# A change to a kernel

A Trainium2 kernel in Tile. Each change is traced through the code before it is run; then its result is given, and at the end why.

## The inputs

From the reference program:

~~~python
kernel_name = 'mk_decoder_preln_d1_seqx_r4_195fe3'
~~~

The reference program's inputs, by name, type and shape:

~~~text
x: float32 [16, 128, 1024]
ctx_4096: float32 [16, 128, 1024]
L0_attn_Wq: float32 [1024, 1024]
L0_attn_Wk: float32 [1024, 256]
L0_attn_Wv: float32 [1024, 256]
L0_attn_Wo: float32 [1024, 1024]
L0_ffn_W_res: float32 [16, 1024]
L0_ffn_W_pre: float32 [4, 1024]
L0_ffn_W_post: float32 [4, 1024]
L0_ffn_H_res_base: float32 [4, 4]
L0_ffn_H_pre_base: float32 [4]
L0_ffn_H_post_base: float32 [4]
L0_ffn_gate: float32 [1]
L0_ffn_W_branch: float32 [256, 256]
~~~

## The kernel

This version passes the check below.

~~~python
import heapq
import math
from contextlib import ExitStack
import numpy as np
import concourse.bass as bass
import concourse.tile as tile
from concourse import mybir
from concourse._compat import with_exitstack
FP = mybir.dt.float32
FR = mybir.dt.float32r
BF = mybir.dt.bfloat16
AF = mybir.ActivationFunctionType
ALU = mybir.AluOpType
AX = mybir.AxisListType
PSUM = bass.MemoryType.PSUM
DRAM = bass.MemoryType.DRAM
B, L, D = 16, 128, 1024
NK = D // 128
HD, NH, NKV = 32, 32, 8
TG = 4
W = TG * 128
NQKV = D + 2 * NKV * HD
ENDS = [7, 13, 16]
TOPK = 9
ITERS = 50
REFRESH = 7
TAU = 0.1
LN_EPS = 1e-5
RMS_EPS = 1.1920929e-07
PERIOD = 33
T_S, T_MX, T_M, T_ST, T_PT, T_SUM, T_DIV, T_OUT = 0, 3.29, 13.22, 1.0, 2.56, 54.8, 422239.83, 5.08
T_LN, T_X, T_DEL, T_TOP, T_WT, T_X2, T_DLD = 7.24, 5, 0, 9.35, 3.53, 2.3, 1.0
T_Z, T_ZT, T_LT, T_LOG, T_XP, T_XPT = 15, 2.82, 0.76, 8.03, 14.22, 1.18
SKS, MIXS = [45.0, 257.52, 400.81, 8, 8, 8], [11.22, 56.61, 24.78, 4, 4, 4]
NB = dict(mz=2, mx=1, hm=1, z=1, pt=4, xt=3, sv=2, s=2, P=2, qn=1, kept=2, corr=2, wT=2, ch=2, c=3, R=2)
HEAD = [[], [0], [1], [1, 0]]
SPEC = [[0, 0, 0, 0], [1, 1, 1, 1], [1, 1, 1, 1], [1, 1, 1, 1]]
BATCHES = 16
NF, SQ = 2, 0
XPA, YA = 0, 2
NEWT = 1
ACC, RSA = 1, 0
T_FILL, T_SPEC = 39.7, 24.48
REUSE, LNA = 'tile', 11
SKPS = [3, 0, 0, 0, 0, 0]
BIG = 3.0e38
NEG = -1.0e30
FIRST = ["ident", "cos", "sin", "f_c", "f_u"]
SECOND = ["mask", "f_k", "f_w", "g", "ge", "go", "sel"]
def constant_matrices():
    m = {}
    inv = (1.0 / np.float32(500000.0) ** (np.arange(0, HD, 2, dtype=np.float32) / np.float32(HD))).astype(np.float32)
    freqs = (np.arange(L, dtype=np.float32)[:, None] * inv[None]).astype(np.float32)
    m["cos"] = np.repeat(np.cos(freqs).T, 8, 0)
    m["sin"] = np.repeat(np.sin(freqs).T, 8, 0)
    p = np.arange(128)
    m["mask"] = np.where(p[None] > p[:, None], NEG, 0.0)
    m["ident"] = np.eye(128)
    t, f = np.arange(128)[:, None], np.arange(64)[None]
    sign = (-1.0) ** t
    even = 2 * np.pi * ((t * f) % 128) / 128
    odd = 2 * np.pi * ((t * (2 * f + 1)) % 256) / 256
    im = -np.sin(even)
    im[:, :1] = sign
    m["f_k"] = np.concatenate([np.cos(even), im], 1)
    m["f_c"] = m["f_k"].copy()
    m["f_c"][127, 0] += 128
    m["f_w"] = np.concatenate([np.cos(odd), -np.sin(odd)], 1)
    m["f_u"] = m["f_w"].copy()
    m["f_u"][127] -= m["f_w"].sum(0)
    g = np.concatenate([np.cos(even), -np.sin(even)], 1).T * 2 / 128
    g[0], g[64] = 0, sign[:, 0] / 128
    m["g"] = g
    ge = np.concatenate([np.cos(even), np.sin(even)], 1).T / 128
    ge[0], ge[64] = 1 / 256, sign[:, 0] / 256
    m["ge"] = ge
    m["go"] = np.concatenate([np.cos(odd), np.sin(odd)], 1).T / 128
    m["sel"] = (p[:, None] % 32 == p[None]) * 1.0
    return np.ascontiguousarray(np.stack([m[k] for k in FIRST + SECOND], 1).astype(np.float32))
def constant_tokens():
    return np.repeat(np.eye(32, dtype=np.float32), 4, 0)
@with_exitstack
def tile_decoder(ctx: ExitStack, tc, x, cx, wqkv, wo, wlog, base, gate, wb, mats, toks, zero, eye4, out):
    nc = tc.nc
    ACT, DVE, POOL, PE, SP = nc.scalar, nc.vector, nc.gpsimd, nc.tensor, nc.sync
    ACT.preload_act_table_set("natural_log_exp_and_others")
    SPQ = (SP, ACT)[SQ]
    cpool = ctx.enter_context(tc.tile_pool(name="const", bufs=1))
    small = ctx.enter_context(tc.tile_pool(name="small", bufs=3))
    dram = ctx.enter_context(tc.tile_pool(name="dram", bufs=1, space=DRAM))
    ident = cpool.tile([128, 128], FP, name="ident")
    qd = [dram.tile([TG, 2, 4, 2, 128, 128], FP, name=f"qd{g}") for g in range(B // TG)]
    kd = [dram.tile([TG, 2, 2, 128, 128], FP, name=f"kd{g}") for g in range(B // TG)]
    vd = [dram.tile([128, 256], FP, name=f"vd{b}") for b in range(B)]
    sd = dram.tile([B, 2, 2, 128, D], FP, name="sd")
    def rsqrt(v, eps):
        ve = small.tile([128, 1], FP, name="ve")
        DVE.tensor_scalar_add(ve, v, eps)
        r = small.tile([128, 1], FP, name="r")
        ACT.activation(r, ve, AF.Ln)
        r0 = small.tile([128, 1], FP, name="r0")
        ACT.activation(r0, r, AF.Exp, scale=-0.5)
        h = small.tile([128, 1], FP, name="h")
        DVE.tensor_scalar(h, r0, ve, r0, ALU.mult, ALU.mult)
        DVE.tensor_scalar(h, h, -0.5, 1.5, ALU.mult, ALU.add)
        r1 = small.tile([128, 1], FP, name="r1")
        DVE.tensor_scalar_mul(r1, r0, h)
        return r1
    def layernorm(o, i):
        st = small.tile([128, 2, 6], FP, name="st")
        for n in range(2):
            DVE.bn_stats(st[:, n, :], i[:, n * 512 : (n + 1) * 512])
        mv = small.tile([128, 2], FP, name="mv")
        DVE.bn_aggr(mv, st)
        r = rsqrt(mv[:, 1:2], LN_EPS)
        DVE.tensor_scalar(o, i, mv[:, 0:1], r, ALU.subtract, ALU.mult)
        return mv[:, 1:2], r
    def layernorm_act(o, i, sums, norm):
        mean = small.tile([128, 1], FP, name="mean")
        DVE.tensor_scalar(mean, sums[:, 0:1], sums[:, 1:2], -1.0 / D, ALU.add, ALU.mult)
        var = small.tile([128, 1], FP, name="var")
        ACT.activation(o, i, AF.Square, bias=mean, accum_out=var)
        DVE.tensor_scalar_mul(var, var, 1.0 / D)
        r = rsqrt(var, LN_EPS)
        if norm:
            DVE.tensor_scalar_mul(mean, mean, r)
            ACT.activation(o, i, AF.Identity, bias=mean, scale=r)
        else:
            DVE.tensor_scalar(o, i, mean, r, ALU.add, ALU.mult)
        return var, r
    def over(a, n):
        return a.unsqueeze(2).to_broadcast([128, a.shape[1], n])
    def repeat(a, n):
        return a.unsqueeze(1).to_broadcast([128, n, a.shape[1]])
    context = ExitStack()
    p2 = context.enter_context(tc.tile_pool(name="att2", bufs=2, side="right"))
    ps_f = ctx.enter_context(tc.tile_pool(name="ps_f", bufs=3, space=PSUM))
    with ExitStack() as att:
        xp = att.enter_context(tc.tile_pool(name="xs", bufs=2))
        wp = att.enter_context(tc.tile_pool(name="w", bufs=1))
        ps_mm = att.enter_context(tc.tile_pool(name="ps_mm", bufs=5, space=PSUM))
        am = p2.tile([128, len(FIRST) - 1, 128], FP, name="am", bufs=1)
        A = {k: am[:, i, :] for i, k in enumerate(FIRST[1:])}
        wh = wp.tile([128, NK, NQKV], FR, name="wh")
        wl = wp.tile([128, NK, NQKV], FR, name="wl")
        nc.scalar.dma_start(out=ident, in_=mats[:, 0, :])
        nc.scalar.dma_start(out=am, in_=mats[:, 1 : len(FIRST), :])
        def weights(j, n):
            k, c = slice(n * 4, n * 4 + 4), slice(j * 256, (j + 1) * 256)
            raw = p2.tile([128, 4, 256], FP, name="raw", padded_shape=[128, 4, 256])
            (SP, nc.scalar)[n].dma_start(out=raw, in_=wqkv[j, n])
            ACT.copy(wh[:, k, c], raw)
            (DVE, POOL)[n].tensor_sub(wl[:, k, c], raw, wh[:, k, c].bitcast(FP))
        def transposed(b, xh, xl):
            xt = p2.tile([128, D], FP, name="xt")
            SP.dma_start(out=xt, in_=x[b])
            layernorm(xt, xt)
            at = slice(b % TG * 128, (b % TG + 1) * 128)
            for h in range(2):
                tp = ps_f.tile([128, 4, 128], FP, name="ps")
                for k in range(4):
                    PE.transpose(tp[:, k, :], xt[:, (4 * h + k) * 128 : (4 * h + k + 1) * 128], ident)
                ACT.copy(xh[h][:, :, at], tp)
                DVE.tensor_sub(xl[h][:, :, at], tp, xh[h][:, :, at].bitcast(FP))
        def spectra(b):
            cb = p2.tile([128, D], FP, name="raw")
            SP.dma_start(out=cb, in_=cx[b])
            for i, m in enumerate(("f_c", "f_u")):
                re, im = sd[b, i, 0], sd[b, i, 1]
                F = p2.tile([128, D], FP, name="F", bufs=NF)
                for n in range(2):
                    cols = slice(n * 512, (n + 1) * 512)
                    ps = ps_f.tile([128, 512], FP, name="ps")
                    PE.matmul(ps, lhsT=A[m], rhs=cb[:, cols], start=True, stop=True)
                    ACT.copy(F[:, cols], ps)
                SPQ.dma_start(out=re[0:64, :], in_=F[0:64, :])
                o = 1 - i
                if o:
                    SPQ.dma_start(out=re[64:65, :], in_=F[64:65, :])
                SPQ.dma_start(out=re[64 + o : 128, :], in_=F[o:64, :])
                for h in range(2):
                    SPQ.dma_start(out=im[64 * h + o : 64 * h + 64, :], in_=F[64 + o : 128, :])
        four = lambda a: a.rearrange("p (t l) -> p t l", t=TG)
        def rotated(xh, xl, col, d):
            xs = []
            for u in range(2):
                ps = ps_mm.tile([128, W], FP, name="mm")
                c = slice(col + u * 128, col + (u + 1) * 128)
                for k in range(NK):
                    h, r = xh[k // 4][:, k % 4, :], xl[k // 4][:, k % 4, :]
                    PE.matmul(ps, lhsT=wh[:, k, c], rhs=h, start=k == 0, stop=False)
                    PE.matmul(ps, lhsT=wh[:, k, c], rhs=r, start=False, stop=False)
                    PE.matmul(ps, lhsT=wl[:, k, c], rhs=h, start=False, stop=k == NK - 1)
                xs.append(ps)
            co, si = repeat(A["cos"], TG), repeat(A["sin"], TG)
            for u in range(2):
                a = p2.tile([128, W], FP, name="ra")
                DVE.tensor_mul(four(a), four(xs[0]), (co, si)[u])
                b = p2.tile([128, W], FP, name="rb")
                DVE.tensor_mul(four(b), four(xs[1]), (si, co)[u])
                POOL.tensor_tensor(a, a, b, (ALU.subtract, ALU.add)[u])
                hi = p2.tile([128, W], FR, name="hi")
                ACT.copy(hi, a)
                lo = p2.tile([128, W], FR, name="lo")
                POOL.tensor_sub(lo, a, hi.bitcast(FP))
                for i, o in enumerate((hi, lo)):
                    SP.dma_start(out=d[:, i, u].rearrange("b c t -> c b t"), in_=four(o.bitcast(FP)))
        def values(g, xh, xl):
            for t in range(TG):
                ps = ps_mm.tile([128, 256], FP, name="mm", padded_shape=[128, W])
                at = slice(t * 128, (t + 1) * 128)
                for k in range(NK):
                    h, r = xh[k // 4][:, k % 4, at], xl[k // 4][:, k % 4, at]
                    vh, vl = wh[:, k, D + 256 :], wl[:, k, D + 256 :]
                    PE.matmul(ps, lhsT=h, rhs=vh, start=k == 0, stop=False)
                    PE.matmul(ps, lhsT=r, rhs=vh, start=False, stop=False)
                    PE.matmul(ps, lhsT=h, rhs=vl, start=False, stop=k == NK - 1)
                v = p2.tile([128, 256], FP, name="v", bufs=1)
                ACT.copy(v, ps)
                SP.dma_start(out=vd[g * TG + t], in_=v)
        def tokens(g):
            xh = [xp.tile([128, 4, W], FR, name=f"xh{h}") for h in range(2)]
            xl = [xp.tile([128, 4, W], FR, name=f"xl{h}") for h in range(2)]
            for t in range(TG):
                transposed(g * TG + t, xh, xl)
                yield xh, xl
        done = [0]
        def more_spectra(n):
            for _ in range(n):
                if done[0] < B:
                    spectra(done[0])
                    done[0] += 1
        blocks = iter([(j, n) for j in (4, 5, 0, 1, 2, 3) for n in range(2)])
        def more_weights(n):
            for _ in range(n):
                if (j := next(blocks, None)) is not None:
                    weights(*j)
        SP.dma_start(out=sd[:, 0, 1, 0:128:64, :], in_=zero)
        for t, ahead in enumerate(tokens(0)):
            for what in HEAD[t]:
                (more_weights if what else more_spectra)(1)
        for g in range(B // TG):
            xh, xl = ahead
            coming = iter(tokens(g + 1) if g + 1 < B // TG else ())
            more_weights(2)
            rotated(xh, xl, D, kd[g])
            more_weights(2)
            values(g, xh, xl)
            for p in range(4):
                more_weights(2)
                rotated(xh, xl, p * 256, qd[g][:, :, p])
                more_spectra(SPEC[g][p])
                ahead = next(coming, None)
    wp = ctx.enter_context(tc.tile_pool(name="wo", bufs=1, reuse_waits=REUSE))
    q1 = ctx.enter_context(tc.tile_pool(name="seq1", bufs=1, reuse_waits=REUSE))
    q2 = ctx.enter_context(tc.tile_pool(name="seq2", bufs=2, reuse_waits=REUSE))
    q3 = ctx.enter_context(tc.tile_pool(name="seq3", bufs=3, reuse_waits=REUSE))
    late = []
    def q_late():
        if not late:
            more_spectra(B)
            context.close()
            late.append(ctx.enter_context(tc.tile_pool(name="late", bufs=1, side="right", reuse_waits=REUSE)))
        return late[0]
    sk = ctx.enter_context(tc.tile_pool(name="sink", bufs=1, reuse_waits=REUSE))
    ps_sc = ctx.enter_context(tc.tile_pool(name="ps_sc", bufs=2, space=PSUM, reuse_waits=REUSE))
    ps_av = ctx.enter_context(tc.tile_pool(name="ps_av", bufs=1, space=PSUM, reuse_waits=REUSE))
    ps_o = ctx.enter_context(tc.tile_pool(name="ps_o", bufs=1, space=PSUM, reuse_waits=REUSE))
    bm = wp.tile([128, len(SECOND), 128], FP, name="bm")
    M = {k: bm[:, i, :] for i, k in enumerate(SECOND)}
    base_sb = wp.tile([128, 24], FP, name="base_sb")
    gate_sb = wp.tile([128, 1], FP, name="gate_sb")
    toks_sb = wp.tile([128, 32], FP, name="toks_sb")
    eye_sb = wp.tile([128, 16], FP, name="eye_sb")
    wlog_sb = wp.tile([128, NK, 32], FP, name="wlog_sb")
    wb_sb = wp.tile([128, 2, 256], FP, name="wb_sb")
    woh = wp.tile([128, NK, D], FR, name="woh")
    wol = wp.tile([128, NK, D], FR, name="wol")
    identb = wp.tile([128, 128], BF, name="identb")
    maskb = wp.tile([128, 128], BF, name="maskb")
    ones = wp.tile([128, 32], FP, name="ones")
    KS = [wp.tile([98, NKV * 128], FR, name=f"ks{i}") for i in range(2)]
    SP.dma_start(out=bm, in_=mats[:, len(FIRST) :, :])
    nc.scalar.dma_start(out=base_sb, in_=base.partition_broadcast(128))
    nc.scalar.dma_start(out=gate_sb, in_=gate.partition_broadcast(128))
    nc.scalar.dma_start(out=toks_sb, in_=toks)
    nc.scalar.dma_start(out=eye_sb, in_=eye4.partition_broadcast(128))
    nc.scalar.dma_start(out=wlog_sb, in_=wlog.rearrange("(k p) n -> p k n", p=128))
    nc.scalar.dma_start(out=wb_sb, in_=wb.rearrange("(k p) n -> p k n", p=128))
    DVE.tensor_copy(identb, ident)
    DVE.tensor_copy(maskb, M["mask"])
    POOL.memset(ones, 1.0)
    NINTH = [wp.tile([128, 4, 8], FP, name=f"ninth{i}") for i in range(3)]
    for i in range(3):
        POOL.memset(NINTH[i], -BIG)
    turn = [0]
    two = wp.tile([128, 1], FP, name="two")
    POOL.memset(two, 2.0)
    for i in range(2):
        POOL.memset(KS[i][96:98, :].bitcast(FP), 1.0)
    def weights_out(c):
        raw = q2.tile([128, D], FP, name="sv", bufs=NB["sv"], padded_shape=[128, D])
        SP.dma_start(out=raw, in_=wo[c * 128 : (c + 1) * 128, :])
        ACT.copy(woh[:, c, :], raw)
        (DVE, POOL)[c % 2].tensor_sub(wol[:, c, :], raw, woh[:, c, :].bitcast(FP))
    sg = wp.tile([128, 1], FP, name="sg")
    DVE.tensor_scalar(sg, gate_sb, -1.0, 87.0, ALU.mult, ALU.min)
    ACT.activation(sg, sg, AF.Exp)
    DVE.tensor_scalar_add(sg, sg, 1.0)
    sig = wp.tile([128, 1], FP, name="sig")
    DVE.reciprocal(sig, sg)
    rest = wp.tile([128, 1], FP, name="rest")
    DVE.tensor_scalar(rest, sig, -1.0, 1.0, ALU.mult, ALU.add)
    diag = wp.tile([128, 16], FP, name="diag")
    DVE.tensor_scalar_mul(diag, eye_sb, rest)
    scale = 1.0 / math.sqrt(HD)
    max_d = [[dram.tile([2, 16, 128], FP, name=f"mx{b}_{f}") for f in range(2)] for b in range(B)]
    def keys(b):
        g, t = divmod(b, TG)
        ks = KS[b % 2]
        rows = kd[g][t].rearrange("i u (d h) t -> i (u d) (h t)", h=8)
        for r, i in enumerate((0, 1, 0)):
            SP.dma_start(out=ks[32 * r : 32 * r + 32, :].bitcast(FP), in_=rows[i])
        return ks
    def queries(b, f):
        g, t = divmod(b, TG)
        qs = q2.tile([98, 2, 1024], FR, name="qs")
        rows = qd[g][t, :, 2 * f : 2 * f + 2].rearrange("i p u (d h) t -> i (u d) p (h t)", h=8)
        for r, i in enumerate((0, 0, 1)):
            SP.dma_start(out=qs[32 * r : 32 * r + 32].bitcast(FP), in_=rows[i])
        return qs.rearrange("r p c -> r (p c)")
    def maxima(b, ks, qs, f):
        mx = small.tile([128, 16], FP, name="mx")
        for s in range(4):
            g = 4 * f + s
            sc = ps_sc.tile([128, 4, 128], FP, name="sc")
            PE.matmul(sc, lhsT=identb, rhs=repeat(maskb, 4), start=True, stop=False)
            for j in range(4):
                h = 4 * s + j
                PE.matmul(
                    sc[:, j, :],
                    lhsT=qs[0:96, h * 128 : (h + 1) * 128],
                    rhs=ks[0:96, g * 128 : (g + 1) * 128],
                    start=False,
                    stop=j == 3,
                )
            DVE.tensor_reduce(mx[:, 4 * s : 4 * s + 4], sc, AX.X, ALU.max)
            yield T_S
        yield T_MX
        tp = ps_sc.tile([16, 128], FP, name="sc", padded_shape=[128, 512])
        PE.transpose(tp, mx, ident)
        nh = q2.tile([16, 128], FR, name="nh")
        ACT.activation(nh, tp, AF.Copy, scale=-1.0)
        nl = q2.tile([16, 128], FR, name="nl")
        DVE.scalar_tensor_tensor(nl, tp, -1.0, nh.bitcast(FP), ALU.mult, ALU.subtract)
        for i, o in enumerate((nh, nl)):
            SP.dma_start(out=max_d[b][f][i], in_=o.bitcast(FP))
        SP.dma_start(out=qs[96:98, :].bitcast(FP), in_=max_d[b][f].rearrange("i h t -> i (h t)"))
    def attended(b, ks, qs, v, f):
        pts = []
        for s in range(4):
            g = 4 * f + s
            st = ps_sc.tile([128, 512], FP, name="sc")
            PE.matmul(
                st, lhsT=ks[:, g * 128 : (g + 1) * 128], rhs=qs[:, s * 512 : (s + 1) * 512], start=True, stop=True
            )
            pt = q3.tile([128, 4, 128], FP, name="pt", bufs=NB["pt"])
            ACT.activation(pt.rearrange("p j t -> p (j t)"), st, AF.Exp, scale=scale)
            POOL.affine_select(
                pt, pt, pattern=[[0, 4], [1, 128]], compare_op=ALU.is_ge, fill=0.0, base=0, channel_multiplier=-1
            )
            pts.append(pt)
            yield T_ST
        yield T_PT
        sm = ps_av.tile([128, 512], FP, name="sm")
        for s, pt in enumerate(pts):
            PE.matmul(sm[32 * s : 32 * s + 32, :], lhsT=ones, rhs=pt, start=True, stop=True)
        av = ps_av.tile([128, 512], FP, name="av")
        for s, pt in enumerate(pts):
            n = (4 * f + s) * HD
            PE.matmul(av[32 * s : 32 * s + 32, :], lhsT=v[:, n : n + HD], rhs=pt, start=True, stop=True)
        R = q2.tile([128, 512], FP, name="R", bufs=NB["R"])
        ACT.activation(R, sm, AF.Ln)
        ACT.activation(R, R, AF.Exp, scale=-1.0)
        c = q2.tile([128, 512], FP, name="c", bufs=NB["c"])
        if NEWT == 0:
            DVE.tensor_mul(c, R, av)
        elif NEWT == 1:
            DVE.scalar_tensor_tensor(c, R, -1.0, sm, ALU.mult, ALU.mult)
            DVE.scalar_tensor_tensor(R, c, 2.0, R, ALU.add, ALU.mult)
            DVE.tensor_mul(c, R, av)
        elif NEWT == 3:
            e = q2.tile([128, 512], FP, name="e", bufs=1)
            DVE.tensor_mul(e, R, sm)
            DVE.tensor_mul(c, R, av)
            DVE.scalar_tensor_tensor(c, e, -2.0, c, ALU.add, ALU.mult)
        else:
            e = q2.tile([128, 512], FP, name="e", bufs=1)
            DVE.tensor_mul(e, R, sm)
            DVE.tensor_mul(c, R, av)
            if NEWT == 2:
                ACT.activation(e, e, AF.Identity, bias=two, scale=-1.0)
            else:
                POOL.tensor_scalar(e, e, -1.0, 2.0, ALU.mult, ALU.add)
            POOL.tensor_mul(c, c, e)
        ch = q2.tile([128, 512], FR, name="ch", bufs=NB["ch"])
        ACT.copy(ch, c)
        cl = q2.tile([128, 512], FR, name="cl", bufs=NB["ch"])
        POOL.tensor_sub(cl, c, ch.bitcast(FP))
        return ch, cl
    def added(xt, n, ps, sums, sign=1.0):
        o = xt[:, n * 512 : (n + 1) * 512]
        DVE.scalar_tensor_tensor(o, ps, sign, o, ALU.mult, ALU.add, accum_out=sums[:, n : n + 1])
    def projected_out(xt, cs, n, sums):
        cols = slice(n * 512, (n + 1) * 512)
        ps = ps_o.tile([128, 512], FP, name="o")
        for k in range(NK):
            h, r = (a[:, (k % 4) * 128 : (k % 4 + 1) * 128] for a in cs[k // 4])
            PE.matmul(ps, lhsT=h, rhs=woh[:, k, cols], start=k == 0, stop=False)
            PE.matmul(ps, lhsT=r, rhs=woh[:, k, cols], start=False, stop=False)
            PE.matmul(ps, lhsT=h, rhs=wol[:, k, cols], start=False, stop=k == NK - 1)
        added(xt, n, ps, sums, -1.0 if NEWT == 3 else 1.0)
    def cross(b, i, of, m, cols):
        ps = ps_f.tile([128, 512], FP, name="ps")
        PE.matmul(ps, lhsT=M[m], rhs=of, start=True, stop=True)
        v = q2.tile([128, 2, 512], FP, name="sv", bufs=NB["sv"], padded_shape=[128, 2, 512])
        SP.dma_start(out=v, in_=sd[b, i, :, :, cols].rearrange("r p c -> p r c"))
        s = q_late().tile([128, 512], FP, name="s", bufs=NB["s"])
        ACT.copy(s[0:64, :], ps[64:128, :])
        ACT.activation(s[64:128, :], ps[0:64, :], AF.Copy, scale=-1.0)
        P = q_late().tile([128, 512], FP, name="P", bufs=NB["P"])
        DVE.tensor_mul(P, v[:, 0, :], ps)
        POOL.tensor_mul(s, s, v[:, 1, :])
        POOL.tensor_add(P, P, s)
        return P
    def delays(b, qn, cols):
        P = cross(b, 0, qn[:, cols], "f_k", cols)
        yield T_X
        cps = ps_f.tile([128, 4, 128], FP, name="ps")
        for i in range(4):
            PE.matmul(cps[:, i, :], lhsT=P[:, i * 128 : (i + 1) * 128], rhs=M["g"], start=True, stop=True)
        corr = q2.tile([128, 4, 128], FP, name="corr", bufs=NB["corr"])
        ACT.copy(corr, cps)
        top = small.tile([128, 4, 8], FP, name="top")
        kept = q2.tile([128, 4, 128], FP, name="kept", bufs=NB["kept"])
        for i in range(4):
            DVE.max(top[:, i, :], corr[:, i, :])
            DVE.match_replace(kept[:, i, :], top[:, i, :], corr[:, i, :], -BIG)
        ninth = NINTH[turn[0] % len(NINTH)]
        turn[0] += 1
        DVE.tensor_reduce(ninth[:, :, 0], kept, AX.X, ALU.max)
        neg = small.tile([128, 4], FP, name="neg")
        POOL.tensor_scalar_mul(neg, top[:, :, 0], -1.0)
        ex = small.tile([128, 4, TOPK], FP, name="ex")
        DVE.tensor_sub(ex[:, :, 0:8], top, top[:, :, 0:1].to_broadcast([128, 4, 8]))
        DVE.tensor_sub(ex[:, :, 8], ninth[:, :, 0], top[:, :, 0])
        ACT.activation(ex, ex, AF.Exp)
        rs = small.tile([128, 4], FP, name="rs")
        DVE.tensor_reduce(rs, ex, AX.X, ALU.add)
        DVE.reciprocal(rs, rs)
        for i in range(4):
            DVE.match_replace(kept[:, i, :], ninth[:, i, :], kept[:, i, :], -BIG)
            ACT.activation(corr[:, i, :], corr[:, i, :], AF.Exp, bias=neg[:, i : i + 1])
            if RSA:
                ACT.activation(corr[:, i, :], corr[:, i, :], AF.Copy, scale=rs[:, i : i + 1])
        if not RSA:
            POOL.tensor_mul(corr, corr, over(rs, 128))
        DVE.scalar_tensor_tensor(kept, kept, -BIG, corr, ALU.is_equal, ALU.mult)
        return kept
    def delayed(b, xt, cols, kept, sums):
        tp = ps_f.tile([128, 4, 128], FP, name="ps")
        for i in range(4):
            PE.transpose(tp[:, i, :], kept[:, i, :], ident)
        wT = q_late().tile([128, 512], FP, name="wT", bufs=NB["wT"])
        ACT.copy(wT, tp.rearrange("p i l -> p (i l)"))
        yield T_WT
        pe = cross(b, 0, wT, "f_k", cols)
        yield T_X2
        po = cross(b, 1, wT, "f_w", cols)
        yield T_X
        o = ps_f.tile([128, 512], FP, name="ps")
        PE.matmul(o, lhsT=M["ge"], rhs=pe, start=True, stop=False)
        PE.matmul(o, lhsT=M["go"], rhs=po, start=False, stop=True)
        added(xt, cols.start // 512, o, sums)
    xd = [dram.tile([128, D], FP, name=f"xd{b}") for b in range(B)]
    zd = [dram.tile([128, D], FP, name=f"zd{b}") for b in range(B)]
    hd = [dram.tile([128, 4, 4], FP, name=f"hd{b}") for b in range(B)]
    def logits(b, xt, lg, sums):
        if YA == 2:
            SP.dma_start(out=out[b], in_=xt)
        z = q_late().tile([128, D], FP, name="z", bufs=NB["z"])
        var, r = layernorm_act(z, xt, sums, LNA & 8) if LNA & 2 else layernorm(z, xt)
        SP.dma_start(out=zd[b], in_=z)
        ms = small.tile([128, 1], FP, name="ms")
        DVE.tensor_scalar(ms, r, var, r, ALU.mult, ALU.mult)
        r = rsqrt(ms, RMS_EPS)
        yield T_Z
        zT = q_late().tile([128, NK, 128], FP, name="zT")
        for h in range(2):
            tp = ps_f.tile([128, 4, 128], FP, name="ps")
            for k in range(4):
                PE.transpose(tp[:, k, :], z[:, (4 * h + k) * 128 : (4 * h + k + 1) * 128], ident)
            ACT.copy(zT[:, 4 * h : 4 * h + 4, :], tp)
        yield T_ZT
        ps = ps_f.tile([128, 128], FP, name="ps", padded_shape=[128, 512])
        for k in range(NK):
            s = slice(32 * (k % 4), 32 * (k % 4) + 32)
            PE.matmul(ps[s, :], lhsT=wlog_sb[:, k, :], rhs=zT[:, k, :], start=k < 4, stop=k >= 4)
        lT = q1.tile([128, 128], FP, name="lT")
        ACT.copy(lT, ps)
        yield T_LT
        ps = ps_f.tile([128, 24], FP, name="ps", padded_shape=[128, 512])
        PE.matmul(ps, lhsT=lT, rhs=M["sel"][:, 0:24], start=True, stop=True)
        DVE.scalar_tensor_tensor(lg, ps, r, base_sb, ALU.mult, ALU.add)
        return z
    def branch(b, xt, z, lg):
        hp = small.tile([128, 2, 4], FP, name="hp")
        l4 = lg[:, 16:24].rearrange("p (k n) -> p k n", k=2)
        mx = small.tile([128, 2], FP, name="mx2")
        DVE.tensor_reduce(mx, l4, AX.X, ALU.max)
        DVE.tensor_sub(hp, l4, mx.unsqueeze(2).to_broadcast([128, 2, 4]))
        ACT.activation(hp, hp, AF.Exp)
        DVE.tensor_reduce(mx, hp, AX.X, ALU.add)
        rx = small.tile([128, 2], FP, name="rx")
        DVE.reciprocal(rx, mx)
        DVE.tensor_mul(hp, hp, rx.unsqueeze(2).to_broadcast([128, 2, 4]))
        xp = q_late().tile([128, 256], FP, name="xp")
        if XPA:
            xs = q_late().tile([128, 2, 256], FP, name="xs")
            ACT.activation(xp, z[:, 0:256], AF.Copy, scale=hp[:, 0, 0:1])
            for n in range(1, 4):
                o = xs[:, n % 2, :]
                ACT.activation(o, z[:, n * 256 : (n + 1) * 256], AF.Copy, scale=hp[:, 0, n : n + 1])
                POOL.tensor_add(xp, xp, o)
        else:
            DVE.tensor_scalar_mul(xp, z[:, 0:256], hp[:, 0, 0:1])
            for n in range(1, 4):
                DVE.scalar_tensor_tensor(xp, z[:, n * 256 : (n + 1) * 256], hp[:, 0, n : n + 1], xp, ALU.mult, ALU.add)
        yield T_XP
        tp = ps_f.tile([128, 2, 128], FP, name="ps", padded_shape=[128, 4, 128])
        for k in range(2):
            PE.transpose(tp[:, k, :], xp[:, k * 128 : (k + 1) * 128], ident)
        xpT = q_late().tile([128, 2, 128], FP, name="xpT")
        ACT.copy(xpT, tp)
        yield T_XPT
        ps = ps_f.tile([128, 256], FP, name="ps", padded_shape=[128, 512])
        for k in range(2):
            PE.matmul(ps, lhsT=xpT[:, k, :], rhs=wb_sb[:, k, :], start=k == 0, stop=k == 1)
        if YA:
            ys = q_late().tile([128, 4, 256], FP, name="mx", bufs=NB["mx"])
            for i in range(4):
                ACT.activation(ys[:, i, :], ps, AF.Copy, scale=hp[:, 1, i : i + 1])
            if YA == 2:
                POOL.dma_start(out=out[b], in_=ys.rearrange("p i c -> p (i c)"), accum_op=ALU.add)
                return
            POOL.tensor_add(xt, xt, ys.rearrange("p i c -> p (i c)"))
        else:
            for i in range(4):
                o = xt[:, i * 256 : (i + 1) * 256]
                DVE.scalar_tensor_tensor(o, ps, hp[:, 1, i : i + 1], o, ALU.mult, ALU.add)
        SP.dma_start(out=out[b] if ACC else xd[b], in_=xt)
    def sinkhorn(Z, n, gi):
        flat = lambda a: a.rearrange("p t i j -> p (t i) j")
        turned = lambda a: a.rearrange("p t i j -> p t j i")
        of_cols = lambda a: a.unsqueeze(2).to_broadcast([128, n, 4, 4])
        uv = sk.tile([128, 2, n, 4], FP, name=f"uv{gi % 2}")
        un, vn = uv[:, 0], uv[:, 1]
        P = sk.tile([128, n, 4, 4], FP, name=f"P{gi % 2}")
        for rows in (True, False):
            m = sk.tile([128, n, 4], FP, name=f"m{gi % 2}")
            m_over = over(m.rearrange("p t i -> p (t i)"), 4)
            l = sk.tile([128, n, 4], FP, name=f"l{gi % 2}")
            if rows:
                DVE.tensor_reduce(m, Z, AX.X, ALU.max)
                DVE.tensor_sub(flat(P), flat(Z), m_over)
            else:
                DVE.tensor_sub(flat(P), flat(Z), over(un.rearrange("p t i -> p (t i)"), 4))
                DVE.tensor_reduce(m, turned(P), AX.X, ALU.max)
                DVE.tensor_sub(P, P, of_cols(m))
            ACT.activation(P, P, AF.Exp)
            DVE.tensor_reduce(l, P if rows else turned(P), AX.X, ALU.add)
            ACT.activation(l, l, AF.Ln)
            DVE.tensor_add(un if rows else vn, m, l)
        assert (ITERS - 1) % REFRESH == 0
        for block in range((ITERS - 1) // REFRESH):
            DVE.tensor_sub(flat(P), flat(Z), over(un.rearrange("p t i -> p (t i)"), 4))
            DVE.tensor_sub(P, P, of_cols(vn))
            ACT.activation(P, P, AF.Exp)
            prod = sk.tile([128, 2, n, 4], FP, name=f"prod{gi % 2}", bufs=2)
            for it in range(REFRESH):
                s = sk.tile([128, 2, n, 4], FP, name=f"s{gi % 2}", bufs=2)
                r = sk.tile([128, 2, n, 4], FP, name=f"r{gi % 2}", bufs=2)
                DVE.tensor_reduce(s[:, 0], P, AX.X, ALU.add)
                DVE.reciprocal(r[:, 0], s[:, 0])
                (POOL if SKPS[gi] & 1 else DVE).tensor_mul(flat(P), flat(P), over(r[:, 0].rearrange("p t i -> p (t i)"), 4))
                DVE.tensor_reduce(s[:, 1], turned(P), AX.X, ALU.add)
                DVE.reciprocal(r[:, 1], s[:, 1])
                (POOL if SKPS[gi] & 2 else DVE).tensor_mul(P, P, of_cols(r[:, 1]))
                if it == 0:
                    POOL.tensor_copy(prod, s)
                else:
                    POOL.tensor_mul(prod, prod, s)
            if block < (ITERS - 1) // REFRESH - 1:
                ACT.activation(prod, prod, AF.Ln)
                DVE.tensor_add(uv, uv, prod)
            yield SKS[gi]
        return P
    def mixed(bs, lg):
        n, gi = len(bs), ENDS.index(bs[-1] + 1)
        Z = sk.tile([128, n, 4, 4], FP, name=f"Z{gi % 2}")
        DVE.tensor_scalar_mul(Z.rearrange("p t i j -> p t (i j)"), lg[:, :, 0:16], 1.0 / TAU)
        H = (yield from sinkhorn(Z, n, gi)).rearrange("p t i j -> p t (i j)")
        DVE.scalar_tensor_tensor(H, H, sig, repeat(diag, n), ALU.mult, ALU.add)
        HT = sk.tile([128, n, 4, 4], FP, name=f"HT{gi % 2}")
        POOL.tensor_copy(HT, H.rearrange("p t (i j) -> p t j i", i=4))
        for t, b in enumerate(bs):
            SP.dma_start(out=hd[b], in_=HT[:, t])
        yield 4
        for t, b in enumerate(bs):
            hs = small.tile([128, 4, 4], FP, name="hs")
            SP.dma_start(out=hs, in_=hd[b].rearrange("(k t) j i -> (t j) k i", k=4))
            z = q_late().tile([128, 4, 256], FP, name="mz", bufs=NB["mz"])
            SP.dma_start(out=z, in_=zd[b].rearrange("(k t) (j c) -> (t j) k c", k=4, j=4))
            xt = q_late().tile([128, 4, 256], FP, name="mx", bufs=NB["mx"])
            if not ACC:
                SP.dma_start(out=xt, in_=xd[b].rearrange("(k t) (j c) -> (t j) k c", k=4, j=4))
            hm = q_late().tile([128, 4, 32, 4], FP, name="hm", bufs=NB["hm"])
            POOL.tensor_mul(
                hm,
                hs.unsqueeze(2).to_broadcast([128, 4, 32, 4]),
                toks_sb.unsqueeze(1).unsqueeze(3).to_broadcast([128, 4, 32, 4]),
            )
            for h in range(2):
                ps = ps_f.tile([128, 2, 256], FP, name="ps")
                for k in range(2):
                    PE.matmul(
                        ps[:, k, :],
                        lhsT=hm[:, 2 * h + k].rearrange("p t i -> p (t i)"),
                        rhs=z[:, 2 * h + k, :],
                        start=True,
                        stop=True,
                    )
                if ACC:
                    ACT.copy(xt[:, 2 * h : 2 * h + 2, :], ps)
                else:
                    DVE.tensor_add(xt[:, 2 * h : 2 * h + 2, :], xt[:, 2 * h : 2 * h + 2, :], ps)
            o = out[b].rearrange("(k t) (j c) -> (t j) k c", k=4, j=4)
            if ACC:
                POOL.dma_start(out=o, in_=xt, accum_op=ALU.add)
            else:
                SP.dma_start(out=o, in_=xt)
            yield MIXS[gi]
    groups = [list(range(a, e)) for a, e in zip([0, *ENDS], ENDS)]
    cols = [slice(0, 512), slice(512, 1024)]
    lgs = {}
    def batch(b):
        if b == 0:
            for c in range(NK):
                weights_out(c)
        ks = keys(b)
        QS = []
        for f in range(2):
            QS.append(queries(b, f))
            yield from maxima(b, ks, QS[f], f)
        v = q2.tile([128, 256], FP, name="v")
        SP.dma_start(out=v, in_=vd[b])
        yield T_M
        cs = []
        for f in range(2):
            cs.append((yield from attended(b, ks, QS[f], v, f)))
        yield T_SUM
        xt = q_late().tile([128, D], FP, name="xt", bufs=NB["xt"])
        SP.dma_start(out=xt, in_=x[b])
        sums = small.tile([128, 2], FP, name="sums", bufs=8)
        for n in range(2):
            projected_out(xt, cs, n, sums)
            yield T_OUT
        qn = q_late().tile([128, D], FP, name="qn", bufs=NB["qn"])
        layernorm_act(qn, xt, sums, LNA & 4) if LNA & 1 else layernorm(qn, xt)
        yield T_LN
        kept = []
        for c in cols:
            kept.append((yield from delays(b, qn, c)))
            yield T_DEL
        yield T_TOP
        sums = small.tile([128, 2], FP, name="sums", bufs=8)
        for c, k in zip(cols, kept):
            yield from delayed(b, xt, c, k, sums)
        yield T_DLD
        bs = next(bs for bs in groups if b in bs)
        if b == bs[0]:
            lgs[bs[0]] = sk.tile([128, len(bs), 24], FP, name="lg", bufs=2)
        lg = lgs[bs[0]][:, b - bs[0], :]
        z = yield from logits(b, xt, lg, sums)
        yield T_LOG
        yield from branch(b, xt, z, lg)
        if b == bs[-1]:
            yield 0.0
            yield from mixed(bs, lgs[bs[0]])
    def fill():
        while done[0] < B and not late:
            more_spectra(1)
            yield T_SPEC
    flows = [(b * PERIOD, b, batch(b)) for b in range(BATCHES)] + [(T_FILL, B, fill())]
    heapq.heapify(flows)
    while flows:
        t, b, flow = heapq.heappop(flows)
        if (wait := next(flow, None)) is not None:
            heapq.heappush(flows, (t + wait, b, flow))
    if not late:
        more_spectra(B)
        context.close()
_OUT = ((B, L, D), np.float32)
def kernel(**inputs):
    import concourse.bacc as bacc
    from concourse.bass_utils import run_bass_kernel_spmd
    a = {k: np.asarray(v) for k, v in inputs.items()}
    wq = a["L0_attn_Wq"].reshape(D, 4, 8, 2, HD // 2).transpose(0, 1, 3, 4, 2).reshape(D, D)
    wk = a["L0_attn_Wk"].reshape(D, 8, 2, HD // 2).transpose(0, 2, 3, 1).reshape(D, 256)
    wo = a["L0_attn_Wo"].reshape(2, 4, 4, HD, D).transpose(0, 2, 1, 3, 4).reshape(D, D)
    wlog = np.concatenate([a["L0_ffn_W_res"], a["L0_ffn_W_pre"], a["L0_ffn_W_post"], np.zeros((8, D), np.float32)]).T
    base = np.concatenate(
        [a["L0_ffn_H_res_base"].reshape(-1), a["L0_ffn_H_pre_base"], a["L0_ffn_H_post_base"]]
    )
    given = {
        "x": a["x"],
        "cx": a["ctx_4096"],
        "wqkv": np.concatenate([wq, wk, a["L0_attn_Wv"]], 1).reshape(2, 4, 128, 6, 256).transpose(3, 0, 2, 1, 4),
        "wo": wo,
        "wlog": wlog,
        "base": base,
        "gate": a["L0_ffn_gate"],
        "wb": a["L0_ffn_W_branch"],
        "mats": constant_matrices(),
        "toks": constant_tokens(),
        "zero": np.zeros((B, 2, D), np.float32),
        "eye4": np.eye(4, dtype=np.float32).reshape(16),
    }
    nc = bacc.Bacc("TRN2", target_bir_lowering=False, num_devices=1)
    arrays, args = {}, []
    for name, v in given.items():
        v = np.ascontiguousarray(v)
        arrays[f"in_{name}"] = v
        args.append(nc.dram_tensor(f"in_{name}", v.shape, mybir.dt.from_np(v.dtype), kind="ExternalInput").ap())
    shape, dtype = _OUT
    args.append(nc.dram_tensor("out_0", shape, mybir.dt.from_np(np.dtype(dtype)), kind="ExternalOutput").ap())
    with tile.TileContext(nc, schedule_with_timeline_sim=True) as tc:
        tile_decoder(tc, *args)
    r = run_bass_kernel_spmd(nc, [arrays], core_ids=[0])
    return r.results[0]["out_0"]
~~~

## The check

Each version is built for the chip and then run in the instruction-level simulator with its race detector on. The run must end, and the outputs must be finite and agree with the reference within bounds. A version can fail by a data race, a semaphore race, a deadlock, NaN or inf, wrong values, a read of memory that it has not written, or a refusal by the build. The simulator fills memory that was never written with NaN and refuses most reads of bytes that still belong to an earlier tile. Tile gives a tile its slot at its first write; tiles of one tag take their slots in the order in which the code first writes them, while other ready work may be reordered; a deadlock over slots is found when the kernel is built.

## Change 1, to the kernel above

~~~diff
--- before.py
+++ after.py
@@ -28,17 +28,16 @@
 LN_EPS = 1e-5
 RMS_EPS = 1.1920929e-07
 PERIOD = 33
-T_S, T_MX, T_M, T_ST, T_PT, T_SUM, T_DIV, T_OUT = 0, 3.29, 13.22, 1.0, 2.56, 54.8, 422239.83, 5.08
+T_S, T_MX, T_M, T_ST, T_PT, T_SUM, T_DIV, T_OUT = 0, 3.29, 13.22, 1.0, 2.56, 46.8, 8.0, 5.08
 T_LN, T_X, T_DEL, T_TOP, T_WT, T_X2, T_DLD = 7.24, 5, 0, 9.35, 3.53, 2.3, 1.0
 T_Z, T_ZT, T_LT, T_LOG, T_XP, T_XPT = 15, 2.82, 0.76, 8.03, 14.22, 1.18
 SKS, MIXS = [45.0, 257.52, 400.81, 8, 8, 8], [11.22, 56.61, 24.78, 4, 4, 4]
-NB = dict(mz=2, mx=1, hm=1, z=1, pt=4, xt=3, sv=2, s=2, P=2, qn=1, kept=2, corr=2, wT=2, ch=2, c=3, R=2)
+NB = dict(mz=2, mx=1, hm=1, z=1, pt=4, xt=3, sv=2, s=2, P=2, qn=1, kept=2, corr=2, wT=2, ch=2, c=2, R=3)
 HEAD = [[], [0], [1], [1, 0]]
 SPEC = [[0, 0, 0, 0], [1, 1, 1, 1], [1, 1, 1, 1], [1, 1, 1, 1]]
 BATCHES = 16
 NF, SQ = 2, 0
 XPA, YA = 0, 2
-NEWT = 1
 ACC, RSA = 1, 0
 T_FILL, T_SPEC = 39.7, 24.48
 REUSE, LNA = 'tile', 11
@@ -101,10 +100,10 @@
         r0 = small.tile([128, 1], FP, name="r0")
         ACT.activation(r0, r, AF.Exp, scale=-0.5)
         h = small.tile([128, 1], FP, name="h")
-        DVE.tensor_scalar(h, r0, ve, r0, ALU.mult, ALU.mult)
+        DVE.scalar_tensor_tensor(h, r0, ve, r0, ALU.mult, ALU.mult)
         DVE.tensor_scalar(h, h, -0.5, 1.5, ALU.mult, ALU.add)
         r1 = small.tile([128, 1], FP, name="r1")
-        DVE.tensor_scalar_mul(r1, r0, h)
+        DVE.tensor_mul(r1, r0, h)
         return r1
     def layernorm(o, i):
         st = small.tile([128, 2, 6], FP, name="st")
@@ -123,7 +122,7 @@
         DVE.tensor_scalar_mul(var, var, 1.0 / D)
         r = rsqrt(var, LN_EPS)
         if norm:
-            DVE.tensor_scalar_mul(mean, mean, r)
+            DVE.tensor_mul(mean, mean, r)
             ACT.activation(o, i, AF.Identity, bias=mean, scale=r)
         else:
             DVE.tensor_scalar(o, i, mean, r, ALU.add, ALU.mult)
@@ -264,7 +263,7 @@
         return late[0]
     sk = ctx.enter_context(tc.tile_pool(name="sink", bufs=1, reuse_waits=REUSE))
     ps_sc = ctx.enter_context(tc.tile_pool(name="ps_sc", bufs=2, space=PSUM, reuse_waits=REUSE))
-    ps_av = ctx.enter_context(tc.tile_pool(name="ps_av", bufs=1, space=PSUM, reuse_waits=REUSE))
+    ps_av = ctx.enter_context(tc.tile_pool(name="ps_av", bufs=2, space=PSUM, reuse_waits=REUSE))
     ps_o = ctx.enter_context(tc.tile_pool(name="ps_o", bufs=1, space=PSUM, reuse_waits=REUSE))
     bm = wp.tile([128, len(SECOND), 128], FP, name="bm")
     M = {k: bm[:, i, :] for i, k in enumerate(SECOND)}
@@ -294,8 +293,6 @@
     for i in range(3):
         POOL.memset(NINTH[i], -BIG)
     turn = [0]
-    two = wp.tile([128, 1], FP, name="two")
-    POOL.memset(two, 2.0)
     for i in range(2):
         POOL.memset(KS[i][96:98, :].bitcast(FP), 1.0)
     def weights_out(c):
@@ -314,6 +311,9 @@
     diag = wp.tile([128, 16], FP, name="diag")
     DVE.tensor_scalar_mul(diag, eye_sb, rest)
     scale = 1.0 / math.sqrt(HD)
+    sum_d, inv_d = (
+        [[dram.tile([4, 512], FP, name=f"{k}{b}_{f}") for f in range(2)] for b in range(B)] for k in ("sum", "inv")
+    )
     max_d = [[dram.tile([2, 16, 128], FP, name=f"mx{b}_{f}") for f in range(2)] for b in range(B)]
     def keys(b):
         g, t = divmod(b, TG)
@@ -372,45 +372,35 @@
             pts.append(pt)
             yield T_ST
         yield T_PT
-        sm = ps_av.tile([128, 512], FP, name="sm")
+        sm = ps_av.tile([128, 512], FP, name="av")
         for s, pt in enumerate(pts):
             PE.matmul(sm[32 * s : 32 * s + 32, :], lhsT=ones, rhs=pt, start=True, stop=True)
+        sums = q2.tile([128, 512], FP, name="R", bufs=NB["R"])
+        ACT.copy(sums, sm)
+        SP.dma_start(out=sum_d[b][f], in_=sums[0:128:32, :])
+        few = small.tile([128, 16], FP, name="few")
+        SP.dma_start(out=few, in_=sum_d[b][f].rearrange("s (p c) -> (s p) c", c=16))
         av = ps_av.tile([128, 512], FP, name="av")
         for s, pt in enumerate(pts):
             n = (4 * f + s) * HD
             PE.matmul(av[32 * s : 32 * s + 32, :], lhsT=v[:, n : n + HD], rhs=pt, start=True, stop=True)
+        inv = small.tile([128, 16], FP, name="inv")
+        DVE.reciprocal(inv, few)
+        SP.dma_start(out=inv_d[b][f].rearrange("s (p c) -> (s p) c", c=16), in_=inv)
         R = q2.tile([128, 512], FP, name="R", bufs=NB["R"])
-        ACT.activation(R, sm, AF.Ln)
-        ACT.activation(R, R, AF.Exp, scale=-1.0)
+        for s in range(4):
+            SP.dma_start(out=R[32 * s : 32 * s + 32, :], in_=inv_d[b][f][s].partition_broadcast(32))
+        yield T_DIV
         c = q2.tile([128, 512], FP, name="c", bufs=NB["c"])
-        if NEWT == 0:
-            DVE.tensor_mul(c, R, av)
-        elif NEWT == 1:
-            DVE.scalar_tensor_tensor(c, R, -1.0, sm, ALU.mult, ALU.mult)
-            DVE.scalar_tensor_tensor(R, c, 2.0, R, ALU.add, ALU.mult)
-            DVE.tensor_mul(c, R, av)
-        elif NEWT == 3:
-            e = q2.tile([128, 512], FP, name="e", bufs=1)
-            DVE.tensor_mul(e, R, sm)
-            DVE.tensor_mul(c, R, av)
-            DVE.scalar_tensor_tensor(c, e, -2.0, c, ALU.add, ALU.mult)
-        else:
-            e = q2.tile([128, 512], FP, name="e", bufs=1)
-            DVE.tensor_mul(e, R, sm)
-            DVE.tensor_mul(c, R, av)
-            if NEWT == 2:
-                ACT.activation(e, e, AF.Identity, bias=two, scale=-1.0)
-            else:
-                POOL.tensor_scalar(e, e, -1.0, 2.0, ALU.mult, ALU.add)
-            POOL.tensor_mul(c, c, e)
+        DVE.tensor_mul(c, R, av)
         ch = q2.tile([128, 512], FR, name="ch", bufs=NB["ch"])
         ACT.copy(ch, c)
         cl = q2.tile([128, 512], FR, name="cl", bufs=NB["ch"])
         POOL.tensor_sub(cl, c, ch.bitcast(FP))
         return ch, cl
-    def added(xt, n, ps, sums, sign=1.0):
+    def added(xt, n, ps, sums):
         o = xt[:, n * 512 : (n + 1) * 512]
-        DVE.scalar_tensor_tensor(o, ps, sign, o, ALU.mult, ALU.add, accum_out=sums[:, n : n + 1])
+        DVE.scalar_tensor_tensor(o, ps, 1.0, o, ALU.mult, ALU.add, accum_out=sums[:, n : n + 1])
     def projected_out(xt, cs, n, sums):
         cols = slice(n * 512, (n + 1) * 512)
         ps = ps_o.tile([128, 512], FP, name="o")
@@ -419,7 +409,7 @@
             PE.matmul(ps, lhsT=h, rhs=woh[:, k, cols], start=k == 0, stop=False)
             PE.matmul(ps, lhsT=r, rhs=woh[:, k, cols], start=False, stop=False)
             PE.matmul(ps, lhsT=h, rhs=wol[:, k, cols], start=False, stop=k == NK - 1)
-        added(xt, n, ps, sums, -1.0 if NEWT == 3 else 1.0)
+        added(xt, n, ps, sums)
     def cross(b, i, of, m, cols):
         ps = ps_f.tile([128, 512], FP, name="ps")
         PE.matmul(ps, lhsT=M[m], rhs=of, start=True, stop=True)
@@ -492,7 +482,7 @@
         var, r = layernorm_act(z, xt, sums, LNA & 8) if LNA & 2 else layernorm(z, xt)
         SP.dma_start(out=zd[b], in_=z)
         ms = small.tile([128, 1], FP, name="ms")
-        DVE.tensor_scalar(ms, r, var, r, ALU.mult, ALU.mult)
+        DVE.scalar_tensor_tensor(ms, r, var, r, ALU.mult, ALU.mult)
         r = rsqrt(ms, RMS_EPS)
         yield T_Z
         zT = q_late().tile([128, NK, 128], FP, name="zT")
~~~

### Trace

1. Hunks in order.
   - Constants: T_SUM 54.8 to 46.8, T_DIV to 8.0, NB `c=2, R=3`, NEWT deleted.
   - `rsqrt`, `layernorm_act` and `ms`: [128,1] products move from pointer-scalar forms to tensor forms.
   - `ps_av`: bufs 1 to 2.
   - `two` and its memset are removed.
   - `sum_d` and `inv_d`: new DRAM tiles, [4,512] per (b,f).
   - `attended`: `sm` takes tag "av"; Ln/Exp and the Newton step are replaced by a copy, a DRAM reshape, a reciprocal on [128,16], a DRAM broadcast and a yield; new small tags "few" and "inv".
   - `added` and `projected_out` lose the sign.

2. Names. Is anything deleted still read? The printed NEWT uses were in `attended` and the last line of `projected_out`, all replaced. `two` was read only in the NEWT == 2 arm. `added` is called with four arguments in `projected_out` and in `delayed`. The `sum_d, inv_d` generator yields exactly two lists, for "sum" and "inv", with 16 by 2 distinct names such as `sum0_0`.

3. Arithmetic of the small hunk. `DVE.scalar_tensor_tensor(h, r0, ve, r0, ALU.mult, ALU.mult)` gives r0·ve·r0, as before. `ms` gives r·var·r. `DVE.tensor_mul(mean, mean, r)` is elementwise on two [128,1] SBUF operands. All start at partition 0, so the two-quadrant condition the Trainium skill gives on its VectorE page (two SBUF inputs starting in different quadrants) is not met. No value changes.

4. PSUM space. Banks are ps_f 3, ps_sc 2, ps_av 2, ps_o 1, total 8. Before, "sm" and "av" took one each. The total is unchanged and exactly full.

5. SBUF space, since the early phase looks tight.
   - `wh` and `wl` are 8·1536·4 = 49152 each, 98304 together.
   - `xs`: four tags, two slots, 8192 each, 65536.
   - `att2`: am 2048, raw/xt/F 24576, ra/rb/hi/lo 16384, v 1024, total 44032.
   - `ident` is 512. These sum to 208384.
   - `small` with 32-byte rounding: 928·3 + 256 = 3040 before; "few" and "inv" add 2·3·64 = 384, giving 3424.
   - Total 211808, against about 212,800 (224 KiB less 16 KiB is about 208 KiB), so about 1,000 remain. Rounding to 64 bytes would already have put the passing version at 213120, over the limit, so the finer rounding holds.

   Late phase: wo about 81888, seq1 512, seq2 55296 (R 6144 plus c 4096, the same sum as before), seq3 8192, late 53248, sink about 7200, const and small 3936. That is about 210300. It fits too.

6. The sum path, first trip b=0, f=0. Each `PE.matmul(sm[32 * s : 32 * s + 32, :], lhsT=ones, rhs=pt...)` has 32 columns of ones, so all 32 rows of quadrant s hold that group's sums. `ACT.copy(sums, sm)` writes all of [128,512]. `sums[0:128:32, :]` names partitions 0, 32, 64, 96, one row per s, giving [4,512]. Is a partition step of 32 allowed? The single-row step rule in the Trainium skill's SBUF page binds compute engines; for DMA, its warnings concern partition steps in later dims, and this one is in dim 0. Every byte read was written by the copy.

7. The reshape. `rearrange("s (p c) -> (s p) c", c=16)` has p = 32, so partition 32s+p takes columns 16p to 16p+15. Strides 512 and 16 merge, because 32·16 = 512. Partition 0 holds s=0 columns 0–15; partition 127 holds s=3 columns 496–511. `inv` goes back through the same map, so `inv_d[b][f][s]` is the reciprocal row for s. `partition_broadcast(32)` yields [32,512] into `R[32 * s : 32 * s + 32, :]`; four trips fill 128 partitions. A source may repeat. `c = R·av` then divides each 32-row block by its own sums. The j and t ordering is the same in `sm` and `av`, as both use rhs=pt.

8. DMA ordering. Could `few` be loaded before `sum_d` lands? Both go on SP, and the Trainium skill's DMA page says one queue does not order them; only the completion semaphore does. `sum_d` and `inv_d` are tiles of a Tile DRAM pool, so the write and the read of one tile form a tracked dependency with a generated wait. `max_d` is handled in this same form. Each DRAM tile is used once, so no write-after-read arises there.

9. Finite values. Is a zero sum possible? `affine_select` zeroes keys beyond the query, and the diagonal term remains. The added rows 96–97 subtract the row maximum, so the largest term is about 1. The reciprocal is finite, and more accurate than Exp(-Ln) before correction.

10. Slots of "av": sm0 and av0 take the two slots; sm1 waits for `ACT.copy(sums, sm)` of f=0; av1 waits at the latest for `DVE.tensor_mul(c, R, av)` of f=0. Neither depends on f=1. A live `sm` and `av` sit in different banks, so PE writing `av` while ACT reads `sm` does not collide.

11. Slots of "R", three: sums0→0, R0→1, sums1→2, R1→0; sums2 and R2 take whichever is free. R1 needs sums0's store done; a held R is freed by its multiply. That multiply needs a "c" slot, freed when `ch` and `cl` two trips back were written. Those need "ch" slots, freed by the previous batch's `projected_out`.

12. Does that chain close into a cycle? Attended now spans 2·(6.56+8) = 29.12, then 46.8, so projection is traced at 75.9 after the start, while the next batch's first `ch` is at 33+14.56 = 47.6. So `ch` of batch 1 is traced before projection of batch 0, as it also was with 54.8 (39.6 against 67.9). Projection of batch 0 needs its own ch/cl, `woh`/`wol`, the single "o" bank (batch 0 first in order), and `xt`. None waits behind batch 1's `ch`. Batch 1 simply holds its c, R and av until then. The same holds for batches 7 and 15.

13. Interleave over T_DIV. Attended of one batch lasts 29.12 and the next starts 33 later, so no second batch enters while R and av are held. Stages after projection shift equally for every batch, leaving their mutual order of P, sv, z and mx tiles as it was. `q_late` first runs after about 95, after the two `fill` spectra at 39.7 and 64.18; `more_spectra(B)` covers any remainder.

14. Weighing. The riskiest new access is the broadcast read of `inv_d[b][f][s]`; it is closed by the write `out=inv_d[b][f].rearrange("s (p c) -> (s p) c", c=16), in_=inv`, which covers all 2048 elements of a tracked tile. The next risk is the slot order of "R" and "av", where steps 10 to 12 reach no cycle, then the narrow early space of step 5. The forecast is a pass.

Verdict before the run: it passes the check (chance of passing: 88 in 100).

### Result

The version deadlocked.

~~~text
DeadlockException: Deadlock detected!
Tile v_3668 (needed by I-3669, InstDMACopy from kernel.py::656) is waiting for a slot of tag 'v' (without tag= or offset=, a tile's tag is its name) of pool 'seq2' (bufs=2); all of that tag's slots are held by v_3273, v_3431.
Tile qs_3379 (needed by I-3380, InstDMACopy from kernel.py::330) is waiting for a slot of tag 'qs' (without tag= or offset=, a tile's tag is its name) of pool 'seq2' (bufs=2); all of that tag's slots are held by qs_3231, qs_3321.
Tile sv_4266 (needed by I-4267, InstDMACopy from kernel.py::417) is waiting for a slot of tag 'sv' (without tag= or offset=, a tile's tag is its name) of pool 'seq2' (bufs=2); all of that tag's slots are held by sv_3959, sv_4013.
Tile xt_5058 (needed by I-5059, InstDMACopy from kernel.py::663) is waiting for a slot of tag 'xt' (without tag= or offset=, a tile's tag is its name) of pool 'late' (bufs=3); all of that tag's slots are held by xt_3746, xt_4102, xt_4560.
Tile sc_3398 (needed by I-3399, InstMatmult from kernel.py::337) is waiting for a slot of tag 'sc' (without tag= or offset=, a tile's tag is its name) of pool 'ps_sc' (bufs=2); all of that tag's slots are held by sc_3384, sc_3391.
Tile o_3822 (needed by I-3823, InstMatmult from kernel.py::409) is waiting for a slot of tag 'o' (without tag= or offset=, a tile's tag is its name) of pool 'ps_o' (bufs=1); all of that tag's slots are held by o_3749.
If the tiles on a line above must be live at the same time, raise bufs= for their tag or give some of them another tag.
  line 737, in kernel: with tile.TileContext(nc, schedule_with_timeline_sim=True) as tc:
~~~

## Trying a fix

The tile numbers fit batches 0 and 1. `qs_3379`, batch 1's f=1 queries, waits for `qs_3231`, batch 0's f=1 queries, while `sc_3384` and `sc_3391` hold both "sc" slots for scores that read `qs_3379`. Batch 0 reaches its f=1 `st` tiles at 26.36 plus T_DIV. With `T_DIV` 8.0 they come at 34.36, 35.36, 36.36 and 37.36, but batch 1 traces its f=1 maxima at 33 + 3.29 = 36.29. The last two `st`, also of tag "sc", queue behind four `sc` tiles, yet must be written before `qs_3231` is freed: a cycle. The v, o, xt and sv lines follow from it. The repair must trace all four `st` before 36.29. A third `qs` slot needs 8192 bytes, which step 5's total does not leave. Shortening T_M by 8.0 keeps T_DIV and restores the passing times of f=1 `st` and projection.

~~~diff
--- before.py
+++ after.py
@@ -29,5 +29,5 @@
 RMS_EPS = 1.1920929e-07
 PERIOD = 33
-T_S, T_MX, T_M, T_ST, T_PT, T_SUM, T_DIV, T_OUT = 0, 3.29, 13.22, 1.0, 2.56, 46.8, 8.0, 5.08
+T_S, T_MX, T_M, T_ST, T_PT, T_SUM, T_DIV, T_OUT = 0, 3.29, 5.22, 1.0, 2.56, 46.8, 8.0, 5.08
 T_LN, T_X, T_DEL, T_TOP, T_WT, T_X2, T_DLD = 7.24, 5, 0, 9.35, 3.53, 2.3, 1.0
 T_Z, T_ZT, T_LT, T_LOG, T_XP, T_XPT = 15, 2.82, 0.76, 8.03, 14.22, 1.18
~~~

With T_M 5.22 the f=1 `st` tiles come at 26.36 to 29.36, before the next batch begins at 33, and projection returns to 87.72, so later stages keep the passing order. The f=1 `c` comes at 40.92, before the next `st` at 44.8. With two "c" slots, `c` may wait for the previous projection, which needs only "o" and `xt`. Space is unchanged. What remains untested is the simulated DRAM reshape and its values. Chance of passing: 88 in 100.

The patched version passed the check.

The run confirms that no slot deadlock is left and that the DRAM reshape gives right values; it was not run on a chip. The patch cures the fault and gives up 8.0 of clock between the `v` load and `attended`. "The repair must trace all four `st` before 36.29" is too strong: separate tags for `st` and the maxima, with one bank each since all eight banks are taken, would also part them. Projection needs not "only "o" and `xt`" but also ch, cl, `woh` and `wol`.

## Why change 1 failed

The deciding rule is stated with the check: tiles of one tag are first written in the order in which the code writes them. A score tile can therefore not pass an earlier-traced maxima tile, even when that one waits for queries that the score tile's own matmul would free. Before the change nothing stood between the halves of `attended`, so batch 0's f=1 scores were all traced by 29.36, before batch 1 began.

On a chip. The build stops while the instructions are being ordered, so no program exists and nothing reaches a chip.

The trace in hindsight. Step 13 went wrong: "Attended of one batch lasts 29.12 and the next starts 33 later, so no second batch enters". It compared attended with attended and assumed nothing else of batch 1 mattered. But batch 1's `maxima` runs from 33 to 39.58, and batch 0's attended from 19.8 to 48.92, so they overlap. Both write tag "sc", and both halves of every batch share tag "qs". Steps 10 to 12 followed "av", "R", "c" and "ch"; no step walked "sc" or "qs".

In the patched version batch 0's attended still runs from 11.8 to 40.92 and overlaps batch 1's maxima, but its last score tile is traced before 33. With the other constants as they are, T_M and T_DIV together decide this.

Step 12 errs in a detail that did not decide the run: batch 1 does not hold R and av until batch 0's projection. Its two "c" tiles take slots that batch 0's `ch` and `cl` have freed, so its multiplies can run and release R and av; only `c` waits for a "ch" slot. Steps 4 and 7 hold, and so does step 5's conclusion that both phases fit. So does step 13's count of two `fill` spectra: `HEAD` and `SPEC` trace 14 of the 16 earlier.

To carry over. When a change adds a wait inside one of several interleaved flows, recompute the trace times of every phase on both sides of it, and replay the order of each shared tag, including tags the diff does not touch, such as "sc" and "qs" here.
